# A change to a kernel

A Trainium2 kernel in raw Bass. Each change is traced through the code before it is run; then its result is given, and at the end why.

## The inputs

From the reference program:

~~~python
kernel_name = 'mk_seq_postln_d1_jaxref_r8_ce12b5'
_drawn_inputs = setup_inputs
def setup_inputs(seed: int=0):
    np.random.seed(seed)
    _w = jnp.asarray
    def _L0_attn_setup():
        import jax, jax.numpy as jnp
        import numpy as np
        LN_EPS = 1e-05
        DENOM_EPS = 1e-06
        NUM_HEADS = 16
        def _layer_norm(x, gamma, beta):
            mu = jnp.mean(x, axis=-1, keepdims=True)
            var = jnp.mean(jnp.square(x - mu), axis=-1, keepdims=True)
            return (x - mu) * jax.lax.rsqrt(var + LN_EPS) * gamma + beta
        key = jax.random.key(seed)
        k1, k2, k3 = jax.random.split(key, 3)
        B, L, D = (4, 512, 128)
        x = jax.random.normal(k1, (B, L, D), dtype=jnp.float32)
        gamma = jnp.ones((D,), dtype=jnp.float32)
        beta = jnp.zeros((D,), dtype=jnp.float32)
        Wqkv = jax.random.normal(k2, (D, 3 * D), dtype=jnp.float32) / np.sqrt(D)
        Wout = jax.random.normal(k3, (D, D), dtype=jnp.float32) / np.sqrt(D)
        return {'x': x, 'gamma': gamma, 'beta': beta, 'Wqkv': Wqkv, 'Wout': Wout}
    _L0_attn_in = _L0_attn_setup()
    def _L0_ffn_setup():
        import jax, jax.numpy as jnp
        import numpy as np
        B, S, D, E, F = (2, 256, 128, 14, 256)
        key = jax.random.key(seed)
        k = jax.random.split(key, 4)
        h = jax.random.normal(k[0], (B, S, D), dtype=jnp.float32)
        router_w = jax.random.normal(k[1], (D, E), dtype=jnp.float32) * 0.02
        w1 = jax.random.uniform(k[2], (E, D, F), dtype=jnp.float32, minval=-1.0, maxval=1.0) * float(np.sqrt(6.0 / D))
        w2 = jax.random.uniform(k[3], (E, F, D), dtype=jnp.float32, minval=-1.0, maxval=1.0) * float(np.sqrt(6.0 / F))
        b1 = jnp.zeros((E, F), dtype=jnp.float32)
        b2 = jnp.zeros((E, D), dtype=jnp.float32)
        return {'h': h, 'router_w': router_w, 'w1': w1, 'b1': b1, 'w2': w2, 'b2': b2}
    _L0_ffn_in = _L0_ffn_setup()
    _d = {'L0_attn_x': _L0_attn_in['x'], 'L0_attn_gamma': _L0_attn_in['gamma'], 'L0_attn_beta': _L0_attn_in['beta'], 'L0_attn_Wqkv': _L0_attn_in['Wqkv'], 'L0_attn_Wout': _L0_attn_in['Wout'], 'L0_ffn_router_w': _L0_ffn_in['router_w'], 'L0_ffn_w1': _L0_ffn_in['w1'], 'L0_ffn_b1': _L0_ffn_in['b1'], 'L0_ffn_w2': _L0_ffn_in['w2'], 'L0_ffn_b2': _L0_ffn_in['b2']}
    _x0 = _d['L0_attn_x']
    _d['L0_attn_x'] = jax.random.normal(jax.random.fold_in(jax.random.key(seed), 1), (2, 1024, 128), dtype=_x0.dtype)
    del _x0
    return _d
def setup_inputs(seed=0):
    import zlib
    import numpy as np
    out = dict(_drawn_inputs(seed))
    spreads = {'L0_attn_gamma': (1.0, 0.6),
     'L0_attn_beta': (0.0, 0.1),
     'L0_ffn_b1': (0.0, 0.784),
     'L0_ffn_b2': (0.0, 0.769)}
    factors = {}
    for name, (base, spread) in spreads.items():
        noise = np.random.default_rng([zlib.crc32(name.encode()), seed]).standard_normal(out[name].shape)
        drawn = base * np.exp(spread * noise) if base else spread * noise
        out[name] = jnp.asarray(drawn.astype(out[name].dtype))
    for name, factor in factors.items():
        out[name] = (out[name] * factor).astype(out[name].dtype)
    return out
~~~

## The kernel

This version passes the check below.

~~~python
from contextlib import ExitStack
import concourse.bass as bass
from concourse import mybir
F32 = mybir.dt.float32
BF16 = mybir.dt.bfloat16
F16 = mybir.dt.float16
I32 = mybir.dt.int32
ALU = mybir.AluOpType
ACT = mybir.ActivationFunctionType
AX = mybir.AxisListType.X
P = 128
D = 128
H, HD = 16, 8
E, F = 14, 256
B, S = 2, 1024
NT = B * S // P
C = 4
NC = NT // C
CB = NC // B
JB = S // P
FC = F // P
ROW = D + 1
WB = F + FC
LN_EPS = 1e-5
DENOM_EPS = 1e-6
U = 4
NP = NT + E - 1
TE = NT + 1
GROUPS = [(0, 4), (4, 8), (8, 12), (12, 14), (14, 15), (15, 16)]
KNOWN = "count() gives the number of experts that begin at or before a step, at most E - 1"
def done_after(j):
    return j - (E - 1) if 0 <= j - (E - 1) < NT else None
def group_of(t):
    return [start <= t < end for start, end in GROUPS].index(True)
def applied_at(j):
    first = [end - 1 + (E - 1) + 1 for start, end in GROUPS]
    return [t for t in range(NT) if first[group_of(t)] + (t - GROUPS[group_of(t)][0]) // 2 == j]
def build(nc, x, gamma, beta, wqkv, wout, router_w, w1, b1, w2, b2, out):
    with ExitStack() as ctx:
        def sb(name, shape, dt=F32):
            return ctx.enter_context(nc.sbuf_tensor(name, shape, dt))
        def ps(name, shape):
            return ctx.enter_context(nc.psum_tensor(name, shape, F32))
        def sem(name):
            return ctx.enter_context(nc.semaphore(name))
        x1_rows = nc.dram_tensor("x1_rows", [B * S, ROW], F32, kind="Internal").ap()
        out_rows = out.rearrange("b s d -> (b s) d")
        ident = sb("ident", [P, P])
        before = sb("before", [P, P], BF16)
        ones = sb("ones", [P, P], BF16)
        head_mask = sb("head_mask", [P, H])
        prio_i = sb("prio_i", [P, E], I32)
        prio = sb("prio", [P, E])
        step_i = sb("step_i", [P, E], I32)
        step_e = sb("step_e", [P, E])
        far = sb("far", [P, E])
        slot_i = sb("slot_i", [P, NT], I32)
        slot_no = sb("slot_no", [P, NT])
        col_i = sb("col_i", [P, P], I32)
        col_no = sb("col_no", [P, P], BF16)
        token_i = sb("token_i", [P, NT], I32)
        token_no = sb("token_no", [P, NT])
        wqkv_sb = sb("wqkv_sb", [P, 3 * D])
        wout_sb = sb("wout_sb", [P, D])
        rw_sb = sb("rw_sb", [P, E])
        vec_rows = sb("vec_rows", [E * FC + 2, P])
        vec_cols = sb("vec_cols", [P, E * FC + 2])
        w1_sb = sb("w1_sb", [P, E, WB])
        w2_sb = sb("w2_sb", [P, E, FC, D])
        b2_rows = sb("b2_rows", [E, D])
        b2_rest = sb("b2_rest", [E, 2, D])
        b2_part = sb("b2_part", [E, 3, D], BF16)
        b2_k = sb("b2_k", [P, E * D], BF16)
        x_sb = sb("x_sb", [P, NT, D])
        stats = sb("stats", [P, NT, 6])
        mv = sb("mv", [P, NT, 2])
        stats2 = sb("stats2", [P, NT, 6])
        mv2 = sb("mv2", [P, NT, 2])
        ve = sb("ve", [P, NT])
        ve2 = sb("ve2", [P, NT])
        rstd = sb("rstd", [P, NT])
        shift = sb("shift", [P, NT])
        rstd2 = sb("rstd2", [P, NT])
        exponent = sb("exponent", [P, C])
        xn = sb("xn", [P, NT, D])
        xn_t = sb("xn_t", [P, NT, P])
        q_exp = sb("q_exp", [P, NT * P])
        q_pos = sb("q_pos", [P, NT * P])
        q_t = sb("q_t", [P, NT, P])
        k_parts = sb("k_parts", [P, 2 * NT, D])
        k_exp, k_pos = k_parts[:, 0:NT, :], k_parts[:, NT:2 * NT, :]
        k_sb = sb("k_sb", [P, NT, D])
        v_sb = sb("v_sb", [P, NT, D + 1])
        kv_h = sb("kv_h", [P, B, D + H])
        den = sb("den", [P, C, H])
        rden = sb("rden", [P, C, H])
        att = sb("att", [P, NT, D])
        att_t = sb("att_t", [P, NT, P])
        pre = sb("pre", [P, NT, D])
        rows = sb("rows", [P, NT, ROW])
        x1_t = sb("x1_t", [P, NT, P])
        top = sb("top", [P, NT])
        is_top = sb("is_top", [P, C, E])
        ranked = sb("ranked", [P, C, E])
        first = sb("first", [P, NT])
        chosen = sb("chosen", [P, NT, E], BF16)
        lower = sb("lower", [P, NT, E], BF16)
        below = sb("below", [P, NT, E])
        e_exp = sb("e_exp", [P, NT, E])
        e_sum = sb("e_sum", [P, NT])
        place_m = sb("place_m", [P, NT, E])
        place_i = sb("place_i", [P, NT], I32)
        tile_i = sb("tile_i", [P, NT], I32)
        spot = sb("spot", [P, NT])
        in_tile = sb("in_tile", [P, NT, NT])
        ids = sb("ids", [P, NT, NT], F16)
        at_spot = sb("at_spot", [P, NT, P], BF16)
        source = sb("source", [P, NT], I32)
        begin_i = sb("begin_i", [P, E], I32)
        btile_i = sb("btile_i", [P, E], I32)
        begun = sb("begun", [P, E])
        count = sb("count", [P, 1])
        step_row = sb("step_row", [1, 32], I32)
        after_b = sb("after_b", [P, NT, E + 1])
        owner = sb("owner", [P, NT, E])
        share = sb("share", [P, NT, E])
        acc = sb("acc", [P, NT, ROW])
        xs_t = sb("xs_t", [P, NT, P])
        w1_cur = sb("w1_cur", [P, U, WB])
        hid = sb("hid", [P, U, FC, P])
        res = k_parts[:, 0:NT, :]
        st3 = sb("st3", [P, NT, 6])
        mv3 = sb("mv3", [P, NT, 2])
        ve3 = sb("ve3", [P, NT])
        rstd3 = sb("rstd3", [P, NT])
        ps_t = ps("ps_t", [P, C, P])
        ps_q = ps("ps_q", [P, C * P])
        ps_kv = ps("ps_kv", [P, C, 2 * D])
        ps_acc = ps("ps_acc", [P, 512])
        ps_num = ps("ps_num", [P, 2, 512])
        ps_o = ps("ps_o", [P, C, P])
        ps_kvh = ps_acc[:, 0:D + 1]
        ps_vec = ps_acc[:, 0:E * FC + 2]
        num_v = ps_num[:, :, 0:2 * (D + H)].rearrange("p b (i n) -> p b i n", i=2)
        def ps_lg(c):
            bank = ps_kv[:, 0, :] if c % 2 else ps_q
            return bank[:, 0:C * E].rearrange("p (i e) -> p i e", e=E)
        ps_rank = ps_acc[:, 0:TE * E].rearrange("p (t e) -> p t e", e=E)
        ps_src = ps_o[:, 0, 0:NT]
        ps_row = ps_t[0:1, 1, 0:32]
        ps_xt = [ps_t[:, 0, :], ps_q[:, 0:P]]
        ps_h = [ps_kv[:, 0, :].rearrange("p (c n) -> p c n", c=FC), ps_kv[:, 2, :].rearrange("p (c n) -> p c n", c=FC)]
        ps_y = [ps_num[:, 0, 0:D], ps_num[:, 1, 0:D]]
        x_in = [sem(f"x_in{c}") for c in range(NC)]
        vec_in, wqkv_in, wout_in, rw_in = sem("vec_in"), sem("wqkv_in"), sem("wout_in"), sem("rw_in")
        w1_in, w2_in, b2_in, b2k_in = sem("w1_in"), sem("w2_in"), sem("b2_in"), sem("b2k_in")
        pool_c = sem("pool_c")
        v_ones = sem("v_ones")
        vec_ps, vec_ok, b1_ok = sem("vec_ps"), sem("vec_ok"), sem("b1_ok")
        consts_ok = sem("consts_ok")
        b2_split, b2k_zero = sem("b2_split"), sem("b2k_zero")
        dve_s = sem("dve_s")
        ve_ok, rstd_ok = sem("ve_ok"), sem("rstd_ok")
        ve2_ok, rstd2_ok = sem("ve2_ok"), sem("rstd2_ok")
        ve3_ok, rstd3_ok = sem("ve3_ok"), sem("rstd3_ok")
        shift_ok = sem("shift_ok")
        xn_ok = sem("xn_ok")
        xt_ps, xt_ok = sem("xt_ps"), sem("xt_ok")
        q_ps, kv_ps = sem("q_ps"), sem("kv_ps")
        q_act, k_act, v_ok = sem("q_act"), sem("k_act"), sem("v_ok")
        q_ok, k_ok = sem("q_ok"), sem("k_ok")
        kvh_ps, kvh_ok = sem("kvh_ps"), sem("kvh_ok")
        num_ps, att_ok = sem("num_ps"), sem("att_ok")
        at_ps, at_ok = sem("at_ps"), sem("at_ok")
        wo_ps, pre_ok = sem("wo_ps"), sem("pre_ok")
        x1_ok, x1t_ps, x1t_ok = sem("x1_ok"), sem("x1t_ps"), sem("x1t_ok")
        lg_ps, chosen_ok, lower_ok = sem("lg_ps"), sem("chosen_ok"), sem("lower_ok")
        below_ok, eexp_ok = sem("below_ok"), sem("eexp_ok")
        weight_ok = sem("weight_ok")
        rk_ps, ids_ok, spot_ok = sem("rk_ps"), sem("ids_ok"), sem("spot_ok")
        src_ps, source_ok = sem("src_ps"), sem("source_ok")
        count_ok, row_ps, steps_ok = sem("count_ok"), sem("row_ps"), sem("steps_ok")
        x1_out = sem("x1_out")
        acc_in = [sem(f"acc_in{t}") for t in range(NT)]
        share_ok = sem("share_ok")
        px_ps, px_ok = sem("px_ps"), sem("px_ok")
        h_ps, hid_ok, y_ps, y_free = sem("h_ps"), sem("hid_ok"), sem("y_ps"), sem("y_free")
        y_ok, st3_ok, mv3_ok = sem("y_ok"), sem("st3_ok"), sem("mv3_ok")
        w1_cur_in = [sem(f"w1_cur_in{k}") for k in range(U)]
        out_in = sem("out_in")
        block = ctx.enter_context(nc.Block())
        N_CONSTS = 7
        (P_IDENT0, P_IDENT, P_BEF0, P_BEFORE, P_ONES, P_HM0, P_HM1, P_HEAD, P_PRIO, P_STEP, P_SLOT, P_COL,
         P_TOKENS, P_EXPONENT) = range(1, 15)
        def experts(engine):
            return nc.values_load_multi_w_load_instructions(step_row[0:1, 0:NP], engines=[engine.engine],
                                                            min_val=0, max_val=E - 1,
                                                            skip_runtime_bounds_check_because=KNOWN)[1]
        def tile_of(j, e):
            return nc.s_assert_within(j - e[j], max(0, j - (E - 1)), min(j, NT - 1),
                                      skip_runtime_bounds_check_because=KNOWN)
        @block.sync
        def _(sp):
            def load_x(c):
                b, h = c // CB, c % CB
                src = x[b].rearrange("(p j) d -> p j d", j=JB)[:, C * h:C * h + C, :]
                sp.dma_start(x_sb[:, C * c:C * c + C, :], src).then_inc(x_in[c], 16)
            load_x(0)
            load_x(1)
            load_x(2)
            load_x(3)
            sp.dma_start(wout_sb[:], wout).then_inc(wout_in, 16)
            sp.dma_start(rw_sb[:], router_w).then_inc(rw_in, 16)
            sp.dma_start(w1_sb[:, :, 0:F], w1.rearrange("e d f -> d e f")).then_inc(w1_in, 16)
            sp.dma_start(w2_sb[:], w2.rearrange("e (c f) d -> f e c d", f=P)).then_inc(w2_in, 16)
            sp.wait_ge(b2_split, 1)
            sp.wait_ge(b2k_zero, 1)
            for i in range(3):
                sp.dma_start(b2_k[i:i + 1, :], b2_part[:, i, :]).then_inc(b2k_in, 16)
            def store_x1(c):
                b, h = c // CB, c % CB
                sp.wait_ge(x1_ok, c + 1)
                sp.wait_ge(weight_ok, c + 1)
                dst = x1_rows.rearrange("(b p j) d -> b p j d", b=B, j=JB)[b][:, C * h:C * h + C, :]
                sp.dma_start(dst, rows[:, C * c:C * c + C, :]).then_inc(x1_out, 16)
            def load_w1(j):
                if j >= U:
                    sp.wait_ge(hid_ok, 2 * (j - U) + 2)
                sp.dma_start(w1_cur[:, j % U, :],
                             w1_sb[:, bass.ds(e[j], 1), :].rearrange("p a n -> p (a n)")).then_inc(w1_cur_in[j % U], 16)
            for c in range(NC):
                store_x1(c)
            sp.wait_ge(w1_in, 16)
            sp.wait_ge(b1_ok, 1)
            sp.wait_ge(steps_ok, 1)
            e = experts(sp)
            for j in range(NP):
                load_w1(j)
            sp.wait_ge(out_in, 16 * NT)
        @block.gpsimd
        def _(pool):
            pool.memset(ident[:], 0.0).then_inc(pool_c, 1)
            pool.wait_ge(pool_c, P_IDENT0)
            pool.affine_select(out=ident[:], in_=ident[:], compare_op=ALU.not_equal, fill=1.0, base=0,
                               pattern=[[-1, P]], channel_multiplier=1).then_inc(pool_c, 1)
            pool.memset(before[:], 1.0).then_inc(pool_c, 1)
            pool.wait_ge(pool_c, P_BEF0)
            pool.affine_select(out=before[:], in_=before[:], compare_op=ALU.is_gt, fill=0.0, base=0,
                               pattern=[[1, P]], channel_multiplier=-1).then_inc(pool_c, 1)
            pool.memset(ones[:], 1.0).then_inc(pool_c, 1)
            pool.memset(head_mask[:], 1.0).then_inc(pool_c, 1)
            pool.wait_ge(pool_c, P_HM0)
            pool.affine_select(out=head_mask[:], in_=head_mask[:], compare_op=ALU.is_ge, fill=0.0, base=0,
                               pattern=[[-HD, H]], channel_multiplier=1).then_inc(pool_c, 1)
            pool.wait_ge(pool_c, P_HM1)
            pool.affine_select(out=head_mask[:], in_=head_mask[:], compare_op=ALU.is_ge, fill=0.0, base=HD - 1,
                               pattern=[[HD, H]], channel_multiplier=-1).then_inc(pool_c, 1)
            pool.iota(prio_i[:], pattern=[[-1, E]], base=E, channel_multiplier=0).then_inc(pool_c, 1)
            pool.iota(step_i[:], pattern=[[-1, E]], base=0, channel_multiplier=1).then_inc(pool_c, 1)
            pool.iota(slot_i[:], pattern=[[P, NT]], base=0, channel_multiplier=1).then_inc(pool_c, 1)
            pool.iota(col_i[:], pattern=[[1, P]], base=0, channel_multiplier=0).then_inc(pool_c, 1)
            for b in range(B):
                t = pool.iota(token_i[:, b * JB:(b + 1) * JB], pattern=[[1, JB]], base=b * S, channel_multiplier=JB)
            t.then_inc(pool_c, 1)
            pool.memset(v_sb[:, :, D:D + 1], 1.0).then_inc(v_ones, 1)
            pool.memset(exponent[:], -0.5).then_inc(pool_c, 1)
            def power(out_, in_, done):
                pool.tensor_tensor(out_, in_, exponent[:, 0:in_.shape[1]], ALU.pow).then_inc(done, 1)
            def rstd_1(c):
                pool.wait_ge(ve_ok, c + 1)
                power(rstd[:, C * c:C * c + C], ve[:, C * c:C * c + C], rstd_ok)
            def rstd_2(c):
                pool.wait_ge(ve2_ok, c + 1)
                power(rstd2[:, C * c:C * c + C], ve2[:, C * c:C * c + C], rstd2_ok)
            def norm1(c):
                pool.wait_ge(x_in[c], 16)
                pool.wait_ge(shift_ok, c)
                for t in range(C * c, C * c + C):
                    pool.tensor_scalar(xn[:, t, :], x_sb[:, t, :], rstd[:, t:t + 1], shift[:, t:t + 1],
                                       ALU.mult, ALU.add).then_inc(xn_ok, 1)
            pool.wait_ge(pool_c, P_EXPONENT)
            rstd_1(0)
            rstd_1(1)
            norm1(1)
            rstd_1(2)
            norm1(2)
            rstd_1(3)
            norm1(3)
            rstd_2(0)
            rstd_2(1)
            rstd_2(2)
            rstd_2(3)
            last_token = pool.to_reg(B * S - 1)
            pool.wait_ge(x1_out, 16 * NC)
            pool.wait_ge(source_ok, 1)
            for t in range(NT):
                pool.indirect_dma_start(acc[:, t, :], None, x1_rows,
                                        bass.IndirectOffsetOnAxis(ap=source[:, t:t + 1], axis=0),
                                        bounds_check=last_token, oob_is_err=False).then_inc(acc_in[t], 16)
            stored = 0
            for j in range(NP + 3):
                for g, (start, end) in enumerate(GROUPS):
                    if done_after(j) == end - 1:
                        pool.wait_ge(ve3_ok, g + 1)
                        power(rstd3[:, start:end], ve3[:, start:end], rstd3_ok)
                for t in applied_at(j):
                    stored += 1
                    pool.wait_ge(y_ok, stored)
                    pool.indirect_dma_start(out_rows, bass.IndirectOffsetOnAxis(ap=source[:, t:t + 1], axis=0),
                                            res[:, t, :], None, bounds_check=last_token,
                                            oob_is_err=False).then_inc(out_in, 16)
        @block.scalar
        def _(act):
            act.dma_start(vec_rows[0:E * FC, :], b1.rearrange("e (c f) -> (e c) f", c=FC)).then_inc(vec_in, 16)
            act.dma_start(vec_rows[E * FC:E * FC + 1, :], gamma.rearrange("(a d) -> a d", a=1)).then_inc(vec_in, 16)
            act.dma_start(vec_rows[E * FC + 1:E * FC + 2, :], beta.rearrange("(a d) -> a d", a=1)).then_inc(vec_in, 16)
            act.dma_start(wqkv_sb[:], wqkv).then_inc(wqkv_in, 16)
            act.dma_start(b2_rows[:], b2).then_inc(b2_in, 16)
            def xt(c):
                act.wait_ge(xt_ps, c + 1)
                act.activation(xn_t[:, C * c:C * c + C, :], ps_t[:], ACT.Identity, bias=vec_cols[:, E * FC + 1:E * FC + 2],
                               scale=vec_cols[:, E * FC:E * FC + 1]).then_inc(xt_ok, 1)
            def q(c):
                act.wait_ge(q_ps, c + 1)
                act.activation(q_exp[:, c * C * P:(c + 1) * C * P], ps_q[:], ACT.Exp).then_inc(q_act, 1)
                act.activation(q_pos[:, c * C * P:(c + 1) * C * P], ps_q[:], ACT.Relu).then_inc(q_act, 1)
            def kv(c):
                act.wait_ge(kv_ps, c + 1)
                act.activation(k_exp[:, C * c:C * c + C, :], ps_kv[:, :, 0:D], ACT.Exp).then_inc(k_act, 1)
                act.activation(k_pos[:, C * c:C * c + C, :], ps_kv[:, :, 0:D], ACT.Relu).then_inc(k_act, 1)
                act.copy(v_sb[:, C * c:C * c + C, 0:D], ps_kv[:, :, D:2 * D]).then_inc(v_ok, 1)
            def at(c):
                act.wait_ge(at_ps, c + 1)
                act.copy(att_t[:, C * c:C * c + C, :], ps_o[:]).then_inc(at_ok, 1)
            def x1t(c):
                act.wait_ge(x1t_ps, c + 1)
                act.copy(x1_t[:, C * c:C * c + C, :], ps_t[:]).then_inc(x1t_ok, 1)
            def eexp(c):
                act.wait_ge(below_ok, c + 1)
                act.activation(e_exp[:, C * c:C * c + C, :], below[:, C * c:C * c + C, :], ACT.Exp).then_inc(eexp_ok, 1)
            act.preload_act_table(ACT.Exp)
            act.wait_ge(vec_ok, 1)
            xt(0)
            xt(1)
            q(0)
            kv(0)
            xt(2)
            q(1)
            kv(1)
            xt(3)
            q(2)
            at(0)
            kv(2)
            at(1)
            q(3)
            kv(3)
            x1t(0)
            x1t(1)
            eexp(0)
            at(2)
            eexp(1)
            at(3)
            x1t(2)
            x1t(3)
            eexp(2)
            eexp(3)
            def tile_t(t):
                act.wait_ge(px_ps, t + 1)
                act.copy(xs_t[:, t, :], ps_xt[t % 2]).then_inc(px_ok, 1)
            def gelu(j, k):
                act.wait_ge(h_ps, j + 1)
                for c in range(FC):
                    act.activation(hid[:, k, c, :], ps_h[j % 2][:, c, :], ACT.Gelu,
                                   bias=w1_cur[:, k, F + c:F + c + 1]).then_inc(hid_ok, 1)
            act.preload_act_table(ACT.Gelu)
            tile_t(0)
            tile_t(1)
            gelu(0, 0)
            for j in range(NP - 1):
                if j + 2 < NT:
                    tile_t(j + 2)
                gelu(j + 1, (j + 1) % U)
        @block.vector
        def _(dve):
            links = [0]
            def link(ins):
                links[0] += 1
                ins.then_inc(dve_s, 1)
                dve.wait_ge(dve_s, links[0])
            def step(ins):
                links[0] += 1
                ins.then_inc(dve_s, 1)
                return links[0]
            def after(n):
                dve.wait_ge(dve_s, n)
            dve.wait_ge(pool_c, P_TOKENS)
            dve.tensor_copy(prio[:], prio_i[:]).then_inc(consts_ok, 1)
            dve.tensor_copy(slot_no[:], slot_i[:]).then_inc(consts_ok, 1)
            dve.tensor_copy(col_no[:], col_i[:]).then_inc(consts_ok, 1)
            dve.tensor_copy(token_no[:], token_i[:]).then_inc(consts_ok, 1)
            dve.tensor_scalar(far[:], step_i[:], float(NT - 1), float(4 * NT), ALU.is_ge,
                              ALU.mult).then_inc(consts_ok, 1)
            dve.memset(after_b[:, :, E:E + 1], 0.0).then_inc(consts_ok, 1)
            dve.wait_ge(consts_ok, N_CONSTS - 1)
            dve.tensor_tensor(step_e[:], far[:], step_i[:], ALU.add).then_inc(consts_ok, 1)
            def stats1(c):
                dve.wait_ge(x_in[c], 16)
                ts = range(C * c, C * c + C)
                for t in ts:
                    last = dve.bn_stats(stats[:, t, :], x_sb[:, t, :])
                link(last)
                for t in ts:
                    last = dve.bn_aggr(mv[:, t, :], stats[:, t, :])
                link(last)
                dve.tensor_scalar(ve[:, C * c:C * c + C], mv[:, C * c:C * c + C, 1], LN_EPS, None,
                                  ALU.add).then_inc(ve_ok, 1)
            def shift1(c):
                o = slice(C * c, C * c + C)
                dve.wait_ge(rstd_ok, c + 1)
                dve.scalar_tensor_tensor(out=shift[:, o], in0=mv[:, o, 0], scalar=-1.0, in1=rstd[:, o],
                                         op0=ALU.mult, op1=ALU.mult).then_inc(shift_ok, 1)
            stats1(0)
            stats1(1)
            dve.wait_ge(rstd_ok, 1)
            for t in range(C):
                dve.tensor_scalar(xn[:, t, :], x_sb[:, t, :], mv[:, t, 0:1], rstd[:, t:t + 1],
                                  ALU.subtract, ALU.mult).then_inc(xn_ok, 1)
            shift1(1)
            dve.wait_ge(vec_ps, 1)
            dve.tensor_copy(vec_cols[:], ps_vec).then_inc(vec_ok, 1)
            stats1(2)
            dve.wait_ge(b2_in, 16)
            link(dve.tensor_copy(b2_part[:, 0, :], b2_rows[:]))
            link(dve.tensor_tensor(b2_rest[:, 0, :], b2_rows[:], b2_part[:, 0, :], ALU.subtract))
            link(dve.tensor_copy(b2_part[:, 1, :], b2_rest[:, 0, :]))
            link(dve.tensor_tensor(b2_rest[:, 1, :], b2_rest[:, 0, :], b2_part[:, 1, :], ALU.subtract))
            dve.tensor_copy(b2_part[:, 2, :], b2_rest[:, 1, :]).then_inc(b2_split, 1)
            dve.memset(b2_k[:].bitcast(I32), 0).then_inc(b2k_zero, 1)
            def elu_q(c):
                o = slice(c * C * P, (c + 1) * C * P)
                dve.wait_ge(q_act, 2 * c + 2)
                dve.scalar_tensor_tensor(out=q_t[:, C * c:C * c + C, :].rearrange("p i n -> p (i n)"), in0=q_exp[:, o],
                                         scalar=1.0, in1=q_pos[:, o], op0=ALU.min, op1=ALU.add).then_inc(q_ok, 1)
            def elu_k(c):
                o = slice(C * c, C * c + C)
                dve.wait_ge(k_act, 2 * c + 2)
                dve.scalar_tensor_tensor(out=k_sb[:, o, :], in0=k_exp[:, o, :], scalar=1.0, in1=k_pos[:, o, :],
                                         op0=ALU.min, op1=ALU.add).then_inc(k_ok, 1)
            def heads(b):
                dve.wait_ge(kvh_ps, b + 1)
                dve.wait_ge(pool_c, P_HEAD)
                dve.tensor_tensor(kv_h[:, b, 0:D].rearrange("p (h e) -> p h e", e=HD),
                                  ps_kvh[:, 0:D].rearrange("p (h e) -> p h e", e=HD),
                                  head_mask[:].unsqueeze(2).to_broadcast([P, H, HD]), ALU.mult).then_inc(kvh_ok, 1)
                dve.tensor_scalar(kv_h[:, b, D:D + H], head_mask[:], ps_kvh[:, D:D + 1], None,
                                  ALU.mult).then_inc(kvh_ok, 1)
            def divide(c):
                dve.wait_ge(num_ps, c + 1)
                link(dve.tensor_scalar(den[:].rearrange("p (b i) h -> p b i h", b=2), num_v[:, :, :, D:D + H],
                                       DENOM_EPS, None, ALU.add))
                link(dve.reciprocal(rden[:], den[:]))
                for b in range(2):
                    t = C * c + 2 * b
                    dve.tensor_tensor(att[:, t:t + 2, :].rearrange("p i (h e) -> p i h e", e=HD),
                                      num_v[:, b, :, 0:D].rearrange("p i (h e) -> p i h e", e=HD),
                                      rden[:, 2 * b:2 * b + 2, :].unsqueeze(3).to_broadcast([P, 2, H, HD]),
                                      ALU.mult).then_inc(att_ok, 1)
            def stats2_(c):
                ts = range(C * c, C * c + C)
                dve.wait_ge(wo_ps, c + 1)
                dve.scalar_tensor_tensor(out=pre[:, C * c:C * c + C, :], in0=x_sb[:, C * c:C * c + C, :], scalar=2.0,
                                         in1=ps_o[:], op0=ALU.mult, op1=ALU.add).then_inc(pre_ok, 1)
                dve.wait_ge(pre_ok, c + 1)
                for t in ts:
                    last = dve.bn_stats(stats2[:, t, :], pre[:, t, :])
                link(last)
                for t in ts:
                    last = dve.bn_aggr(mv2[:, t, :], stats2[:, t, :])
                link(last)
                dve.tensor_scalar(ve2[:, C * c:C * c + C], mv2[:, C * c:C * c + C, 1], LN_EPS, None,
                                  ALU.add).then_inc(ve2_ok, 1)
            def x1(c):
                dve.wait_ge(rstd2_ok, c + 1)
                for t in range(C * c, C * c + C):
                    last = dve.tensor_scalar(rows[:, t, 0:D], pre[:, t, :], mv2[:, t, 0:1], rstd2[:, t:t + 1],
                                             ALU.subtract, ALU.mult)
                last.then_inc(x1_ok, 1)
            def route(c):
                o = slice(C * c, C * c + C)
                lg = ps_lg(c)
                prio_b = prio[:].unsqueeze(1).to_broadcast([P, C, E])
                top_b = top[:, o].unsqueeze(2).to_broadcast([P, C, E])
                dve.wait_ge(lg_ps, c + 1)
                link(dve.tensor_reduce(top[:, o], lg, AX, ALU.max))
                link(dve.tensor_tensor(is_top[:], lg, top_b, ALU.is_equal))
                link(dve.tensor_tensor(ranked[:], is_top[:], prio_b, ALU.mult))
                link(dve.tensor_reduce(first[:, o], ranked[:], AX, ALU.max))
                first_b = first[:, o].unsqueeze(2).to_broadcast([P, C, E])
                dve.tensor_tensor(lower[:, o, :], first_b, prio_b, ALU.is_gt).then_inc(lower_ok, 1)
                dve.tensor_tensor(chosen[:, o, :], prio_b, first_b, ALU.is_equal).then_inc(chosen_ok, 1)
                dve.tensor_tensor(below[:, o, :], lg, top_b, ALU.subtract).then_inc(below_ok, 1)
            def weigh(c):
                o = slice(C * c, C * c + C)
                dve.wait_ge(eexp_ok, c + 1)
                link(dve.tensor_reduce(e_sum[:, o], e_exp[:, o, :], AX, ALU.add))
                dve.reciprocal(rows[:, o, D], e_sum[:, o]).then_inc(weight_ok, 1)
            def place():
                dve.wait_ge(rk_ps, NC)
                link(dve.tensor_tensor(place_m[:], ps_rank[:, 0:NT, :], chosen[:], ALU.mult))
                with nc.allow_low_precision(reason="places are whole numbers below 2**24"):
                    link(dve.tensor_reduce(place_i[:], place_m[:], AX, ALU.add))
                link(dve.tensor_scalar(tile_i[:], place_i[:], 7, None, ALU.logical_shift_right))
                dve.scalar_tensor_tensor(out=spot[:], in0=tile_i[:], scalar=float(-P), in1=place_i[:],
                                         op0=ALU.mult, op1=ALU.add)
                link(dve.tensor_tensor(in_tile[:], col_i[:, 0:NT].unsqueeze(1).to_broadcast([P, NT, NT]),
                                       tile_i[:].unsqueeze(2).to_broadcast([P, NT, NT]), ALU.is_equal))
                dve.tensor_tensor(ids[:], in_tile[:], token_no[:].unsqueeze(2).to_broadcast([P, NT, NT]),
                                  ALU.mult).then_inc(ids_ok, 1)
                for t in range(NT):
                    dve.tensor_scalar(at_spot[:, t, :], col_no[:], spot[:, t:t + 1], None,
                                      ALU.is_equal).then_inc(spot_ok, 1)
            def steps():
                link(dve.tensor_copy(begin_i[:], ps_rank[:, NT, :]))
                link(dve.tensor_scalar(btile_i[:], begin_i[:], 7, None, ALU.logical_shift_right))
                link(dve.tensor_tensor(begun[:, 1:E], btile_i[:, 1:E], step_e[:, 1:E], ALU.is_le))
                dve.tensor_reduce(count[:], begun[:, 1:E], AX, ALU.add).then_inc(count_ok, 1)
            def sources():
                dve.wait_ge(src_ps, 1)
                dve.tensor_copy(source[:], ps_src).then_inc(source_ok, 1)
            def owned():
                link(dve.tensor_tensor(after_b[:, :, 0:E], begin_i[:].unsqueeze(1).to_broadcast([P, NT, E]),
                                       slot_no[:].unsqueeze(2).to_broadcast([P, NT, E]), ALU.is_le))
                link(dve.tensor_tensor(owner[:], after_b[:, :, 0:E], after_b[:, :, 1:E + 1], ALU.subtract))
            shift1(2)
            stats1(3)
            elu_q(0)
            shift1(3)
            elu_k(0)
            elu_q(1)
            elu_k(1)
            dve.wait_ge(consts_ok, N_CONSTS)
            heads(0)
            divide(0)
            elu_q(2)
            divide(1)
            stats2_(0)
            elu_k(2)
            elu_q(3)
            x1(0)
            stats2_(1)
            elu_k(3)
            x1(1)
            route(0)
            heads(1)
            weigh(0)
            divide(2)
            route(1)
            divide(3)
            stats2_(2)
            weigh(1)
            stats2_(3)
            x1(2)
            dve.wait_ge(w1_in, 16)
            dve.tensor_copy(w1_sb[:, :, F:WB],
                            vec_cols[:, 0:E * FC].rearrange("p (e c) -> p e c", c=FC)).then_inc(b1_ok, 1)
            x1(3)
            route(2)
            weigh(2)
            route(3)
            weigh(3)
            place()
            steps()
            sources()
            dve.wait_ge(row_ps, 1)
            dve.tensor_copy(step_row[:], ps_row).then_inc(steps_ok, 1)
            owned()
            dve.wait_ge(steps_ok, 1)
            e = experts(dve)
            def weighted(t):
                dve.wait_ge(acc_in[t], 16)
                dve.tensor_scalar(share[:, t, :], owner[:, t, :], acc[:, t, D:D + 1], None,
                                  ALU.mult).then_inc(share_ok, 1)
            def add(j):
                tile = acc[:, bass.ds(tile_of(j, e), 1), 0:D].rearrange("p a d -> p (a d)")
                dve.wait_ge(share_ok, min(j, NT - 1) + 1)
                dve.wait_ge(y_ps, j + 1)
                if j:
                    dve.wait_ge(y_free, j)
                dve.scalar_tensor_tensor(out=tile, in0=ps_y[j % 2],
                                         scalar=share[:].rearrange("p t e -> p (t e)")[:, bass.ds(tile_of(j, e) * E + e[j], 1)],
                                         in1=tile, op0=ALU.mult, op1=ALU.add).then_inc(y_free, 1)
            def apply(t):
                dve.wait_ge(rstd3_ok, group_of(t) + 1)
                dve.tensor_scalar(res[:, t, :], acc[:, t, 0:D], mv3[:, t, 0:1], rstd3[:, t:t + 1],
                                  ALU.subtract, ALU.mult).then_inc(y_ok, 1)
            for j in range(NP + 3):
                if j < NT:
                    weighted(j)
                if j < NP:
                    add(j)
                t = done_after(j)
                if t is not None:
                    dve.wait_ge(y_free, j + 1)
                    dve.bn_stats(st3[:, t, :], acc[:, t, 0:D]).then_inc(st3_ok, 1)
                for a in applied_at(j):
                    apply(a)
                if t is not None:
                    dve.wait_ge(st3_ok, t + 1)
                    dve.bn_aggr(mv3[:, t, :], st3[:, t, :]).then_inc(mv3_ok, 1)
                for start, end in GROUPS:
                    if t == end - 1:
                        dve.wait_ge(mv3_ok, end)
                        dve.tensor_scalar(ve3[:, start:end], mv3[:, start:end, 1], LN_EPS, None,
                                          ALU.add).then_inc(ve3_ok, 1)
        @block.tensor
        def _(pe):
            def mm(o, l, r, start=True, stop=True):
                return pe.matmul(o, l, r, start=start, stop=stop)
            def tr_x(c):
                pe.wait_ge(xn_ok, C * c + C)
                if c:
                    pe.wait_ge(xt_ok, c)
                for i in range(C):
                    last = pe.transpose(ps_t[:, i, :], xn[:, C * c + i, :], ident[:])
                last.then_inc(xt_ps, 1)
            def proj_q(c):
                pe.wait_ge(xt_ok, c + 1)
                if c:
                    pe.wait_ge(q_act, 2 * c)
                mm(ps_q[:], wqkv_sb[:, 0:D], xn_t[:, C * c:C * c + C, :].rearrange("p i n -> p (i n)")).then_inc(q_ps, 1)
            def proj_kv(c):
                if c:
                    pe.wait_ge(v_ok, c)
                    pe.wait_ge(k_act, 2 * c)
                for i in range(C):
                    last = mm(ps_kv[:, i, :], xn_t[:, C * c + i, :], wqkv_sb[:, D:3 * D])
                last.then_inc(kv_ps, 1)
            def sum_kv(c):
                if c == CB:
                    pe.wait_ge(kvh_ok, 2)
                pe.wait_ge(k_ok, c + 1)
                pe.wait_ge(v_ok, c + 1)
                for t in range(C * c, C * c + C):
                    last = mm(ps_kvh, k_sb[:, t, :], v_sb[:, t, :], t % JB == 0, t % JB == JB - 1)
                if c % CB == CB - 1:
                    last.then_inc(kvh_ps, 1)
            def num(c):
                pe.wait_ge(kvh_ok, 2 * (c // CB) + 2)
                pe.wait_ge(q_ok, c + 1)
                if c:
                    pe.wait_ge(att_ok, 2 * c)
                for i in range(C):
                    last = mm(num_v[:, i // 2, i % 2, :], q_t[:, C * c + i, :], kv_h[:, c // CB, :])
                last.then_inc(num_ps, 1)
            def tr_att(c):
                pe.wait_ge(att_ok, 2 * c + 2)
                if c:
                    pe.wait_ge(pre_ok, c)
                for i in range(C):
                    last = pe.transpose(ps_o[:, i, :], att[:, C * c + i, :], ident[:])
                last.then_inc(at_ps, 1)
            def proj_out(c):
                pe.wait_ge(at_ok, c + 1)
                for i in range(C):
                    last = mm(ps_o[:, i, :], att_t[:, C * c + i, :], wout_sb[:])
                last.then_inc(wo_ps, 1)
            def tr_x1(c):
                pe.wait_ge(x1_ok, c + 1)
                pe.wait_ge(xt_ok, NC)
                if c:
                    pe.wait_ge(x1t_ok, c)
                for i in range(C):
                    last = pe.transpose(ps_t[:, i, :], rows[:, C * c + i, 0:D], ident[:])
                last.then_inc(x1t_ps, 1)
            def logits(c):
                pe.wait_ge(x1t_ok, c + 1)
                if c == 0:
                    pe.wait_ge(q_act, 2 * NC)
                elif c == 1:
                    pe.wait_ge(k_act, 2 * NC)
                    pe.wait_ge(v_ok, NC)
                else:
                    pe.wait_ge(below_ok, c - 1)
                for i in range(C):
                    last = mm(ps_lg(c)[:, i, :], x1_t[:, C * c + i, :], rw_sb[:])
                last.then_inc(lg_ps, 1)
            def ranks(c):
                pe.wait_ge(lower_ok, c + 1)
                pe.wait_ge(chosen_ok, c + 1)
                if c == 0:
                    pe.wait_ge(kvh_ok, 2 * B)
                for t in range(C * c, C * c + C):
                    mm(ps_rank, ones[:], lower[:, t:t + 1, :].to_broadcast([P, TE, E]), t == 0, False)
                    if t + 1 < NT:
                        mm(ps_rank[:, t + 1:NT, :], ones[:], chosen[:, t:t + 1, :].to_broadcast([P, NT - 1 - t, E]),
                           False, False)
                mm(ps_rank[:, C * c:C * c + C, :], before[:], chosen[:, C * c:C * c + C, :],
                   False, c == NC - 1).then_inc(rk_ps, 1)
            def invert():
                pe.wait_ge(ids_ok, 1)
                pe.wait_ge(pre_ok, NC)
                for t in range(NT):
                    pe.wait_ge(spot_ok, t + 1)
                    last = mm(ps_src, at_spot[:, t, :], ids[:, t, :], t == 0, t == NT - 1)
                last.then_inc(src_ps, 1)
            pe.wait_ge(pool_c, P_IDENT)
            pe.wait_ge(vec_in, 48)
            pe.transpose(ps_vec, vec_rows[:], ident[0:E * FC + 2, 0:E * FC + 2]).then_inc(vec_ps, 1)
            tr_x(0)
            tr_x(1)
            pe.wait_ge(wqkv_in, 16)
            proj_q(0)
            proj_kv(0)
            tr_x(2)
            proj_q(1)
            proj_kv(1)
            pe.wait_ge(v_ones, 1)
            pe.wait_ge(vec_ok, 1)
            sum_kv(0)
            tr_x(3)
            proj_q(2)
            sum_kv(1)
            num(0)
            proj_kv(2)
            tr_att(0)
            num(1)
            pe.wait_ge(wout_in, 16)
            proj_out(0)
            proj_q(3)
            tr_att(1)
            proj_kv(3)
            proj_out(1)
            sum_kv(2)
            tr_x1(0)
            pe.wait_ge(rw_in, 16)
            logits(0)
            tr_x1(1)
            sum_kv(3)
            num(2)
            pe.wait_ge(pool_c, P_ONES)
            pe.wait_ge(consts_ok, N_CONSTS)
            ranks(0)
            logits(1)
            tr_att(2)
            num(3)
            proj_out(2)
            ranks(1)
            tr_att(3)
            proj_out(3)
            tr_x1(2)
            logits(2)
            tr_x1(3)
            ranks(2)
            logits(3)
            ranks(3)
            invert()
            pe.wait_ge(count_ok, 1)
            pe.wait_ge(x1t_ok, NC)
            mm(ps_row, count[:], ident[:, 0:32]).then_inc(row_ps, 1)
            def turn(t):
                pe.wait_ge(acc_in[t], 16)
                if t >= 2:
                    pe.wait_ge(px_ok, t - 1)
                pe.transpose(ps_xt[t % 2], acc[:, t, 0:D], ident[:]).then_inc(px_ps, 1)
            def hidden(j):
                pe.wait_ge(px_ok, min(j, NT - 1) + 1)
                pe.wait_ge(w1_cur_in[j % U], 16 * (j // U) + 16)
                tile = xs_t[:, bass.ds(tile_of(j, e), 1), :].rearrange("p a n -> p (a n)")
                for c in range(FC):
                    last = mm(ps_h[j % 2][:, c, :], w1_cur[:, j % U, c * P:(c + 1) * P], tile)
                last.then_inc(h_ps, 1)
            def output(j):
                pe.wait_ge(hid_ok, 2 * j + 2)
                if j >= 2:
                    pe.wait_ge(y_free, j - 1)
                for c in range(FC):
                    mm(ps_y[j % 2], hid[:, j % U, c, :], w2_sb[:, bass.ds(e[j], 1), c, :].rearrange("p a n -> p (a n)"),
                       c == 0, False)
                mm(ps_y[j % 2], ones[:], b2_k[:, bass.ds(e[j] * D, D)], False, True).then_inc(y_ps, 1)
            pe.wait_ge(steps_ok, 1)
            e = experts(pe)
            pe.wait_ge(w2_in, 16)
            pe.wait_ge(b2k_in, 48)
            turn(0)
            turn(1)
            hidden(0)
            for j in range(NP):
                if j + 1 < NP:
                    hidden(j + 1)
                if j + 2 < NT:
                    turn(j + 2)
                output(j)
INPUTS = ["L0_attn_x", "L0_attn_gamma", "L0_attn_beta", "L0_attn_Wqkv", "L0_attn_Wout", "L0_ffn_router_w",
          "L0_ffn_w1", "L0_ffn_b1", "L0_ffn_w2", "L0_ffn_b2"]
def kernel(**inputs):
    import numpy as np
    import concourse.bacc as bacc
    from concourse.bass_utils import run_bass_kernel_spmd
    nc = bacc.Bacc("TRN2", target_bir_lowering=False, num_devices=1)
    arrays, args = {}, []
    for name in INPUTS:
        arrays[name] = np.ascontiguousarray(inputs[name])
        args.append(nc.dram_tensor(name, arrays[name].shape, F32, kind="ExternalInput").ap())
    out = nc.dram_tensor("out", arrays["L0_attn_x"].shape, F32, kind="ExternalOutput").ap()
    build(nc, *args, out)
    result = run_bass_kernel_spmd(nc, [arrays], core_ids=[0])
    return result.results[0]["out"]
~~~

## The check

Each version is built for the chip and then run in the instruction-level simulator with its race detector on. The run must end, and the outputs must be finite and agree with the reference within bounds. A version can fail by a data race, a semaphore race, a deadlock, NaN or inf, wrong values, a read of memory that it has not written, or a refusal by the build. The simulator fills memory that was never written with NaN and refuses most reads of bytes that still belong to an earlier tile.

## Change 1, to the kernel above

~~~diff
--- before.py
+++ after.py
@@ -145,6 +145,7 @@
         def ps_lg(c):
             bank = ps_kv[:, 0, :] if c % 2 else ps_q
             return bank[:, 0:C * E].rearrange("p (i e) -> p i e", e=E)
+        ps_idle = ps_num[:, 0, 288:512]
         ps_rank = ps_acc[:, 0:TE * E].rearrange("p (t e) -> p t e", e=E)
         ps_src = ps_o[:, 0, 0:NT]
         ps_row = ps_t[0:1, 1, 0:32]
@@ -616,6 +617,9 @@
         def _(pe):
             def mm(o, l, r, start=True, stop=True):
                 return pe.matmul(o, l, r, start=start, stop=stop)
+            def keep_busy(n):
+                for i in range(n):
+                    mm(ps_idle, ones[:], b2_k[:, 0:224])
             def tr_x(c):
                 pe.wait_ge(xn_ok, C * c + C)
                 if c:
@@ -734,10 +738,13 @@
             tr_x1(0)
             pe.wait_ge(rw_in, 16)
             logits(0)
+            pe.wait_ge(pool_c, P_ONES)
+            pe.wait_ge(b2k_in, 48)
+            keep_busy(14)
             tr_x1(1)
             sum_kv(3)
+            keep_busy(3)
             num(2)
-            pe.wait_ge(pool_c, P_ONES)
             pe.wait_ge(consts_ok, N_CONSTS)
             ranks(0)
             logits(1)
@@ -745,15 +752,23 @@
             num(3)
             proj_out(2)
             ranks(1)
+            keep_busy(2)
             tr_att(3)
+            keep_busy(4)
             proj_out(3)
+            keep_busy(22)
             tr_x1(2)
+            keep_busy(4)
             logits(2)
             tr_x1(3)
+            keep_busy(4)
             ranks(2)
             logits(3)
+            keep_busy(10)
             ranks(3)
+            keep_busy(14)
             invert()
+            keep_busy(3)
             pe.wait_ge(count_ok, 1)
             pe.wait_ge(x1t_ok, NC)
             mm(ps_row, count[:], ident[:, 0:32]).then_inc(row_ps, 1)
@@ -780,8 +795,9 @@
             pe.wait_ge(steps_ok, 1)
             e = experts(pe)
             pe.wait_ge(w2_in, 16)
-            pe.wait_ge(b2k_in, 48)
+            keep_busy(24)
             turn(0)
+            keep_busy(6)
             turn(1)
             hidden(0)
             for j in range(NP):
~~~

### Trace

1. The diff, hunk by hunk.
 - Hunk 1: adds `ps_idle = ps_num[:, 0, 288:512]`, a view of 224 fp32 columns in the first of `ps_num`'s two banks. It allocates nothing.
 - Hunk 2: adds `keep_busy(n)`, n matmuls of `ones[:]` and `b2_k[:, 0:224]` into `ps_idle`, with start and stop both true and no increment.
 - Hunk 3: moves `pool_c >= P_ONES` up, adds `b2k_in >= 48`, then `keep_busy(14)` before `tr_x1(1)` and `keep_busy(3)` before `num(2)`.
 - Hunk 4: calls of 2, 4, 22, 4, 4, 10, 14 and 3 between `ranks(1)` and the `count_ok` wait.
 - Hunk 5: removes the late `b2k_in` wait, adds `keep_busy(24)` before `turn(0)` and `keep_busy(6)` before `turn(1)`.

2. Operand legality. `ones` is [128,128] BF16 and `b2_k` is [128, 14*128 = 1792] BF16, so columns 0:224 exist. The output is 128 partitions by 224 fp32, bytes 1152 to 2048 of one 2 KiB bank. Each `ps_num[:, b, :]` row is 512 fp32, exactly a bank, so no matmul crosses one. The moving size of 224 is below 512. Legal.

3. Are the operands written before the first read? `ones` comes from the Pool memset, the fifth `pool_c` increment, and `P_ONES` is 5. `b2_k` is zeroed in full by `dve.memset(b2_k[:].bitcast(I32), 0)`, then SP waits `b2k_zero` and copies three rows, 3*16 = 48. The PE waits for 48 ahead of the first `keep_busy(14)`. Both waits precede every call, and the deleted late `b2k_in` wait is covered by the earlier one on the same queue.

4. Can the earlier `b2k_in` wait deadlock? SP's three row copies need `b2_split` and `b2k_zero`, which DVE issues after `stats1(2)` and `b2_in`. Before those, DVE waits on `pool_c`, `rstd_ok`, `vec_ps`, `x_in` and its own `consts_ok` and `dve_s`. `vec_ps` is the first PE instruction, and none of the others needs the PE. SP issues the row copies before `store_x1(0)`. No cycle.

5. Do the start flags harm an accumulation? On the Trainium skill's page on PSUM, a first matmul clears the written-bits of the whole bank over the quadrants it covers. Groups in this bank are `num_v[:, 0, ...]`, each a single matmul with start and stop, and `ps_y[0]`, whose three matmuls in `output(j)` are consecutive with no `keep_busy` between. All calls end before `hidden(0)`. Data in columns 0:272 is not touched, so `num` results keep their values.

6. Who else uses the bank? `num_v` covers columns 0:272 of both `ps_num` banks, written by `num(c)` and read on VectorE by `divide(c)`: once for `den`, then once per b for `att`. The bytes are disjoint from 288:512. The same skill page says, however, that TensorE writing and VectorE reading one bank and quadrant at once raises a collision even at disjoint columns, so that ordering must be by bank. So each call needs an ordering against the `divide` of the latest `num`.

7. `keep_busy(14)`: the latest `num` is `num(1)`. Before this call comes `tr_att(1)` with `pe.wait_ge(att_ok, 2 * c + 2)`, that is 4. Each `divide` gives 2 increments after its reads, so 4 means both reads of `divide(1)` are done. Ordered. `keep_busy(3)` before `num(2)` sits behind the same wait, and `num(2)` itself is a TensorE write in program order, with no reader between.

8. `keep_busy(2)` after `ranks(1)`: the PE sequence is `num(2)`, `ranks(0)`, `logits(1)`, `tr_att(2)`, `num(3)`, `proj_out(2)`, `ranks(1)`, `keep_busy(2)`, `tr_att(3)`. `num(3)` fills the bank and increments `num_ps` to 4, which releases `divide(3)`. The wait that shows `divide(3)` finished is `att_ok >= 8`, in `tr_att(3)`, one place after the call. Does anything between supply it earlier?
 - `tr_att(2)` and `num(3)` wait `att_ok >= 6`, which is only `divide(2)`.
 - `proj_out(2)` waits `at_ok >= 3`, given by ScalarE's `at(2)` after `at_ps` 3; no link to `divide(3)`.
 - `ranks(1)` waits `lower_ok >= 2` and `chosen_ok >= 2`, both from `route(1)`. DVE order is `divide(2)`, `route(1)`, `divide(3)`, so `route(1)` ends before `divide(3)` begins.
 - `keep_busy` holds no wait.
 No line closes it.

9. Does the overlap occur in time? `ranks(1)` is released by `chosen_ok`, the second-last result of `route(1)`. DVE then does one subtraction and starts `divide(3)`: one add reading both banks, a reciprocal, then two multiplies reading bank 0 and bank 1. The PE meanwhile runs nine matmuls: four of 238 columns, four of at most 154, and one of 56, then the two writes. Both streams last about a microsecond after the same release, so the writes can land while bank 0 is read. An ordering check needs no exact timing: the two accesses have no path between them.

10. The remaining calls. `keep_busy(4)` follows `tr_att(3)`, so `att_ok >= 8` is met, and no VectorE read of the bank remains until `add(0)`. The calls of 22, 4, 4, 10, 14 and 3 sit in that quiet period. `keep_busy(24)` and `keep_busy(6)` precede `output(0)`, the first writer of `ps_y[0]`; `add(0)` waits `y_ps >= 1`, behind them on the same queue, where matmuls complete in order. These are closed.

11. Weighing. Operands, initialisation, flags and waits hold, and numerically the idle columns are never read. The one open access is the `keep_busy(2)` placed ahead of `tr_att(3)`'s wait, against `divide(3)`'s reads in the first `ps_num` bank. The forecast is a PSUM bank conflict there; the doubt is whether the detector judges by bank or by byte, since the columns are disjoint.

Verdict before the run: it fails with a data race (chance of passing: 24 in 100).

### Result

The version failed with a data race.

~~~text
PsumBankConflict: PSUM bank conflict (core 0): DVE READ(ps_num) and the earlier PE WRITE(ps_num) both use PSUM bank 5, partitions 0-31, and nothing orders them: the earlier instruction is PE instruction #146 and engine DVE is only synchronized with PE instructions through #131.
Prior Instruction I-2031 :  PE Matmult out=[dt.float32@ps_num_set+288:[[1024, 128], [1, 224]]] in=[dt.bfloat16@b2_k_set:[[1792, 128], [1, 224]], dt.bfloat16@ones_set:[[128, 128], [1, 128]]] start_tensor_calc=True stop_tensor_calc=True tile_size=(128, 128) tile_position=(0, 0) 
Current Instruction I-876 : DVE TensorScalarPtr wait:S[num_ps]>=4 out=[dt.float32@den_set:[[64, 128], [1, 64]]] in=[dt.float32@ps_num_set+128:[[1024, 128], [512, 2], [144, 2], [1, 16]], 0.000001] op0=AluOpType.add reverse0=False op1=AluOpType.bypass reverse1=False apply_transpose=False is_tensor_scalar_addr=False is_scalar_tensor_tensor=False is_tensor_tensor_scan=False negate_second_output=False  update:S[dve_s]++1
~~~

## Trying a fix

Step 8 found this fault. PE #146 is the second `keep_busy(2)` matmul; DVE's `num_ps` >= 4 covers only #131, the end of `num(3)`. The current read is `divide(3)`'s `den` add in bank 5. The repair supplies `att_ok` >= 8 before the two matmuls.

~~~diff
--- before.py
+++ after.py
@@ -753,4 +753,5 @@
             proj_out(2)
             ranks(1)
+            pe.wait_ge(att_ok, 2 * NC)
             keep_busy(2)
             tr_att(3)
~~~

The eighth `att_ok` increment follows every `ps_num` read of `divide(3)`, so both idle writes become ordered after them. DVE reaches that increment with `num(3)` and `logits(1)` already issued, and `tr_att(3)` demands the same count next, so no cycle appears. Every other call has its ordering: those before `num(2)` by `att_ok` >= 4, the later ones by the count of 8. What remains is a fault hidden behind the first. Chance of passing: 93 in 100.

The patched version passed the check.

The run confirms that, with `att_ok` >= 8 awaited before the two idle matmuls, the check finds nothing further; it was not run on a chip. The patch cures the fault and keeps every `keep_busy` call. It gives up only the overlap of those two matmuls with `divide(3)`, whose end `tr_att(3)` awaits next anyway. Raising `keep_busy(4)` after `tr_att(3)` to 6 and dropping the early call would be another place; no run tested that.

## Why change 1 failed

The deciding rule, from the message and the Trainium skill's PSUM page, goes by bank and quadrant: disjoint columns of one bank still conflict. Before the change, the next TensorE write to this bank after `num(3)` was in `output(0)`, behind the wait in `tr_att(3)`. A run of the failing version on the chip would be at risk whenever the two overlap: that page reports the collision error and mostly wrong data for a colliding reader.

The trace in hindsight. The forecast before the first run was right, by the real cause. Step 8 decided it, and the pass of the patched version, which adds only the wait that step 8 found missing, bears it out.

Step 6 is false in one number, which step 5 also uses. `num_v` covers columns 0:288, not 0:272, since `2 * (D + H)` is 2 * 144. The view starts at exactly 288, so the bytes are still disjoint.

Step 9's "about a microsecond" for both streams is an estimate without a run, and the finding does not need it.

The first result settles step 11's doubt: for two engines in PSUM the detector judges by bank and partitions, not by bytes. The patched version's pass agrees with step 11 that this access was the only open one.

To carry over. When filler matmuls are added into unused columns of a shared PSUM bank, check for each call that every read or write by another engine in that bank and the quadrants written is ordered either before the call or after it, whichever columns it uses. A wait on the PE's queue in the next helper does not hold back a call ahead of it.
